# Decoder layer: selective state-space scan, WKV cross-attention, ternary feed-forward

A Trainium2 kernel in raw Bass, and a series of changes to it. Each change is traced through the code, then its result is given.

The kernel handles the batch in groups of `NB` = 4 sequences, and each group's scan takes 64 slots, 16 states times `MT` = 4 channel blocks. Each engine runs its own instruction stream; inside the slots of group g, tables such as `PE_FRONT` and `ACT_BACK` place the projections of group g+1 and the attention and feed-forward work of group g-1. In a slot the tensor engine transposes the scan input into one of two `psR` banks, VectorE scans it into a ring of four `state` buffers, GpSimd multiplies by C once per state of four slots, and the tensor engine sums into `psY`. Apart from one prologue sum that goes to `psY`, all other matmul results pass through the two `psM` banks as numbered tiles, announced by `tile_done` and released by `bank_read`. Semaphore counts that grow with g order everything, and a prologue runs the front work of group 0.

## The inputs

The reference program's inputs, by name, type and shape:

~~~text
x: float32 [16, 128, 256]
ctx_2048: float32 [16, 128, 256]
L0_attn_in_proj_w: float32 [256, 1024]
L0_attn_conv_w: float32 [512, 1, 4]
L0_attn_conv_b: float32 [512]
L0_attn_x_proj_w: float32 [512, 160]
L0_attn_dt_proj_w: float32 [128, 512]
L0_attn_dt_proj_b: float32 [512]
L0_attn_A_log: float32 [512, 16]
L0_attn_D: float32 [512]
L0_attn_out_proj_w: float32 [512, 256]
L0_xattn_w: float32 [256]
L0_xattn_u: float32 [256]
L0_ffn_weight: float32 [256, 256]
L0_ffn_bias: float32 [256]
~~~

## The kernel

This version passes the check below.

~~~python
from contextlib import ExitStack
from concourse import mybir
from concourse.alu_op_type import AluOpType as ALU
F32 = mybir.dt.float32
ACT = mybir.ActivationFunctionType
AX_X = mybir.AxisListType.X
P = 128
LN_EPS = 1e-5
TERNARY_EPS = 1e-10
ROUND_MAGIC = 12582912.0
NEG_INF = -1e38
VEC_LOADS = 8
INIT_STEPS = 10
TERN_STEPS = 9
def build_decoder(nc, x, ctxT, in_proj_w, conv_w, conv_b, x_proj_w, dt_proj_w, dt_proj_b, A_log, D_skip,
                  out_proj_w, wkv_w, wkv_u, ffn_wT, ffn_b, out):
    BATCH, T, HID = x.shape
    INTER, NSTATE = A_log.shape
    RANK = dt_proj_w.shape[0]
    KCONV = conv_w.shape[2]
    assert T == P and RANK == P
    NB = 4
    GROUPS = BATCH // NB
    TOK = NB * T
    MT = INTER // P
    CT = HID // P
    SLOTS = NSTATE * MT
    PAD = KCONV - 1
    STATE_RING, C_RING = 4, 4
    LN_VAR, LN_STEPS = 2 * NB + 1, 2 * NB + 5
    FRONT_TILES, BACK_TILES = 22, 10
    F_XNT, F_HID, F_GATE, F_DTIN, F_BC, F_BT, F_DT, F_DTUT = 0, 2, 6, 10, 11, 12, 14, 18
    B_OUT, B_KT, B_YT, B_X3T, B_FFN = 0, 2, 4, 6, 8
    PER_ITER = FRONT_TILES + BACK_TILES
    def front_tile(g, k):
        base = (0, 0) if isinstance(g, int) and g == 0 else (PER_ITER * g - BACK_TILES, PER_ITER // 2 * g - BACK_TILES // 2)
        return base[0] + k, k % 2, base[1] + k // 2
    def back_tile(g, k):
        if isinstance(g, int) and g == GROUPS - 1:
            number = GROUPS * FRONT_TILES + (GROUPS - 1) * BACK_TILES
            return number + k, k % 2, number // 2 + k // 2
        return PER_ITER * g + 2 * FRONT_TILES + k, k % 2, PER_ITER // 2 * g + FRONT_TILES + k // 2
    with ExitStack() as ctx:
        def sb(name, shape):
            return ctx.enter_context(nc.sbuf_tensor(name, shape, F32))
        def sem(name):
            return ctx.enter_context(nc.semaphore(name))
        def wait(eng, s, count):
            if not (isinstance(count, int) and count <= 0):
                eng.wait_ge(s, count)
        ident = sb("ident", [P, P])
        w_in = sb("w_in", [P, CT, 2 * INTER])
        w_x = sb("w_x", [P, MT, RANK + 2 * NSTATE])
        w_dt = sb("w_dt", [P, INTER])
        w_out = sb("w_out", [P, MT, HID])
        w_ffnT = sb("w_ffnT", [P, CT, HID])
        ffn_bias = sb("ffn_bias", [P, HID])
        taps = sb("taps", [P, MT, KCONV])
        conv_bias = sb("conv_bias", [P, MT])
        dt_bias = sb("dt_bias", [P, MT])
        skip = sb("skip", [P, MT])
        A_neg = sb("A_neg", [P, MT, NSTATE])
        decay_w = sb("decay_w", [P, CT])
        bonus_u = sb("bonus_u", [P, CT])
        decay_row = sb("decay_row", [P, CT, NB, T])
        small = sb("small", [P, 4])
        xin = sb("xin", [P, NB, HID])
        stats = [sb("stats_f", [P, NB, 6]), sb("stats_b", [P, NB, 6])]
        meanvar = [sb("meanvar_f", [P, NB, 2]), sb("meanvar_b", [P, NB, 2])]
        rstd = [sb("rstd_f", [P, 4, NB]), sb("rstd_b", [P, 4, NB])]
        xn = sb("xn", [P, NB, HID])
        xnT = sb("xnT", [P, CT, TOK])
        hidden = sb("hidden", [P, MT, NB, PAD + T])
        conv = sb("conv", [P, MT, TOK])
        u = sb("u", [P, 2, MT, TOK])
        gate = sb("gate", [P, 2, MT, TOK])
        bcT = sb("bcT", [P, TOK])
        b_col = sb("b_col", [P, 2, NB, NSTATE])
        sp_log = sb("sp_log", [P, MT, TOK])
        dt = sb("dt", [P, MT, NB, T])
        dtuT = sb("dtuT", [P, NB, INTER])
        decay = sb("decay", [P, 2, MT, NB, T])
        inT = sb("inT", [P, 2, NB, INTER])
        state = sb("state", [P, STATE_RING, MT, TOK])
        c_rep = sb("c_rep", [P, C_RING, TOK])
        x2 = sb("x2", [P, NB, HID])
        onew = sb("onew", [P, CT * TOK])[:, :]
        vT = sb("vT", [P, CT * TOK])
        oprev = sb("oprev", [P, CT * NB, T])
        pbuf = sb("pbuf", [P, 1 + CT * TOK])
        qbuf = sb("qbuf", [P, 1 + CT * TOK])
        sp_lin = conv
        dtu = sp_log
        dt_in = xn[:, 0:2, :].rearrange("p b c -> p (b c)")
        z = conv
        ex_upd = sp_log[:, :, :].rearrange("p (h c) t -> p h (c t)", h=2)
        ex_out = conv[:, :, :].rearrange("p (h c) t -> p h (c t)", h=2)
        x3T = xnT
        outb = vT[:, :].rearrange("p (b c) -> p b c", b=NB)
        w_ffn = x2[:, 0:CT, :]
        ones = vT[:, 0:P]
        def dead_gate(gp, half):
            return gate[:, gp, CT * half:CT * half + CT, :].rearrange("p c t -> p (c t)")
        def dead_u(gp, half):
            return u[:, gp, CT * half:CT * half + CT, :].rearrange("p c t -> p (c t)")
        psY = ctx.enter_context(nc.psum_tensor("psY", [P, MT, TOK], F32))
        psR = ctx.enter_context(nc.psum_tensor("psR", [P, 2, TOK], F32))
        psM = ctx.enter_context(nc.psum_tensor("psM", [P, 2, TOK], F32))
        c_dram = nc.dram_tensor("c_rows", (GROUPS, NSTATE, TOK), F32, kind="Internal").ap()
        ld = {k: sem("ld_" + k) for k in ("vec", "w_in", "w_x", "w_dt", "w_out", "w_ffn")}
        ld_x, ld_x2, ld_ctx, ld_c = sem("ld_x"), sem("ld_x2"), sem("ld_ctx"), [sem(f"ld_c{i}") for i in range(C_RING)]
        c_stored, out_stored = sem("c_stored"), sem("out_stored")
        pool_init, dve_init, a_init = sem("pool_init"), sem("dve_init"), sem("a_init")
        tern_dve, tern_pe = sem("tern_dve"), sem("tern_pe")
        tile_done = sem("tile_done")
        bank_read = [sem("bank_read0"), sem("bank_read1")]
        ln_dve, ln_act = [sem("ln_dve_f"), sem("ln_dve_b")], [sem("ln_act_f"), sem("ln_act_b")]
        xn_ok = [sem("xn_f_ok"), sem("xn_b_ok")]
        conv_ok, u_ok, sp_exp, sp_ln, dt_ok, dtu_ok = (sem("conv_ok"), sem("u_ok"), sem("sp_exp"), sem("sp_ln"),
                                                       sem("dt_ok"), sem("dtu_ok"))
        decay_ok, inT_ok, ring_ok, scan_ok, prod_ok, sum_ok = (sem("decay_ok"), sem("inT_ok"), sem("ring_ok"),
                                                              sem("scan_ok"), sem("prod_ok"), sem("sum_ok"))
        skip_ok, z_ok, omax_ok, oprev_ok = sem("skip_ok"), sem("z_ok"), sem("omax_ok"), sem("oprev_ok")
        upd_arg, upd_exp, out_arg, out_exp = sem("upd_arg"), sem("upd_exp"), sem("out_arg"), sem("out_exp")
        ev_upd_ok, ev_out_ok, p_ok, q_ok = sem("ev_upd_ok"), sem("ev_out_ok"), sem("p_ok"), sem("q_ok")
        den_ok, rec_ok, num_ok, y_ok = sem("den_ok"), sem("rec_ok"), sem("num_ok"), sem("y_ok")
        x3b_ok = sem("x3b_ok")
        x_g = x.rearrange("(g b) t c -> g t b c", b=NB)
        ctx_g = ctxT.rearrange("(c p) (g t) -> g p c t", p=P, g=GROUPS)
        out_g = out.rearrange("(g b) t c -> g t b c", b=NB)
        def tile_read(eng, tile):
            _, bank, turn = tile
            eng.wait_ge(bank_read[bank], turn + 1)
        PE_BACK = {5: [0], 6: [1], 11: [2], 12: [3], 27: [4], 28: [5], 33: [6], 34: [7], 37: [8], 38: [9]}
        PE_FRONT = {39: [0], 40: [1], 41: [2], 42: [3], 43: [4], 44: [5], 45: [6], 46: [7], 47: [8], 48: [9],
                    50: [10], 51: [11], 53: [12], 54: [13], 55: [14], 56: [15], 57: [16], 58: [17],
                    63: [18, 19, 20, 21]}
        ACT_BACK = {11: [0], 15: [1], 16: [2], 19: [3], 23: [4], 25: [5], 28: [6], 35: [7], 38: [8], 39: [9]}
        ACT_FRONT = {40: [0], 43: [1], 44: [2], 45: [3], 46: [4], 47: [5], 48: [6], 49: [7], 50: [8], 51: [9],
                     52: [10, 11], 53: [12], 58: [13], 59: [14], 60: [15], 61: [16, 17], 63: [18, 19, 20, 21]}
        DVE_BACK = {0: [0], 6: [1], 7: [2], 8: [3], 10: [4], 14: [5], 16: [6], 18: [7], 21: [8], 22: [9], 24: [10],
                    26: [11], 28: [12], 29: [13], 30: [14], 32: [15], 38: [16], 39: [17]}
        DVE_FRONT = {35: [0], 37: [1], 43: [2], 45: [3], 51: [4], 52: [5], 54: [6], 55: [7], 60: [8]}
        POOL_BACK = {0: [0], 4: [1], 5: [2], 7: [3]}
        POOL_FRONT = {14: [0]}
        SP_BACK = {9: [1]}
        SP_FRONT = {5: [0], 12: [1]}
        def pieces(table, at, piece, g):
            for k in table.get(at, []):
                piece(g, k)
        block = ctx.enter_context(nc.Block())
        @block.sync
        def _(sp):
            def front_piece(g, k):
                if k == 0:
                    wait(sp, xn_ok[0], NB * g)
                    sp.dma_start(xin[:, :, :], x_g[g]).then_inc(ld_x, 16)
                else:
                    tile_read(sp, front_tile(g, F_BC))
                    sp.dma_start(c_dram[g], bcT[NSTATE:2 * NSTATE, :]).then_inc(c_stored, 16)
            def back_piece(g, k):
                if k == 0:
                    if isinstance(g, int) and g == 0:
                        sp.wait_ge(tern_dve, TERN_STEPS)
                    else:
                        tile_read(sp, back_tile(g - 1, B_FFN + 1))
                    sp.dma_start(x2[:, :, :], x_g[g]).then_inc(ld_x2, 16)
                    wait(sp, out_stored, 2 * 16 * g)
                    sp.dma_start(vT[:, :].rearrange("p (c t) -> p c t", c=CT), ctx_g[g]).then_inc(ld_ctx, 16)
                else:
                    for h in range(2):
                        tile_read(sp, back_tile(g, B_FFN + h))
                        sp.dma_start(out_g[g][:, 2 * h:2 * h + 2], outb[:, 2 * h:2 * h + 2]).then_inc(out_stored, 16)
            def broadcast_c(g, n):
                wait(sp, prod_ok, NSTATE * g + n - C_RING + 1)
                if n == 0:
                    sp.wait_ge(c_stored, 16 * (g + 1))
                sp.dma_start(c_rep[:, n % C_RING, :], c_dram[g, n:n + 1, :].broadcast_to((P, TOK))).then_inc(ld_c[n % C_RING], 16)
            front_piece(0, 0)
            sp.dma_start(w_in[:, :, :], in_proj_w.rearrange("(k p) n -> p k n", p=P)).then_inc(ld["w_in"], 16)
            sp.dma_start(taps[:, :, :], conv_w.rearrange("(m p) a k -> p m (a k)", p=P)).then_inc(ld["vec"], 16)
            for dst, src in ((conv_bias, conv_b), (dt_bias, dt_proj_b), (skip, D_skip), (decay_w, wkv_w), (bonus_u, wkv_u)):
                sp.dma_start(dst[:, :], src).then_inc(ld["vec"], 16)
            sp.dma_start(A_neg[:, :, :], A_log.rearrange("(m p) n -> p m n", p=P)).then_inc(ld["vec"], 16)
            sp.dma_start(ffn_bias[:, :], ffn_b.rearrange("(a n) -> a n", a=1).broadcast_to((P, HID))).then_inc(ld["vec"], 16)
            sp.dma_start(w_x[:, :, :], x_proj_w.rearrange("(m p) n -> p m n", p=P)).then_inc(ld["w_x"], 16)
            sp.dma_start(w_dt[:, :], dt_proj_w).then_inc(ld["w_dt"], 16)
            sp.dma_start(w_ffn, ffn_wT.rearrange("(c p) o -> p c o", p=P)).then_inc(ld["w_ffn"], 16)
            sp.dma_start(w_out[:, :, :], out_proj_w.rearrange("(m p) n -> p m n", p=P)).then_inc(ld["w_out"], 16)
            front_piece(0, 1)
            def iteration(g, back, front):
                for n in range(NSTATE):
                    broadcast_c(g, n)
                    if back and n == 0:
                        back_piece(g - 1, 0)
                    if back:
                        pieces(SP_BACK, n, back_piece, g - 1)
                    if front:
                        pieces(SP_FRONT, n, front_piece, g + 1)
            iteration(0, False, True)
            for g in range(1, GROUPS - 1):
                iteration(g, True, True)
            iteration(GROUPS - 1, True, False)
            back_piece(GROUPS - 1, 0)
            back_piece(GROUPS - 1, 1)
            sp.wait_ge(out_stored, 2 * 16 * GROUPS)
        @block.tensor
        def _(pe):
            def open_tile(tile):
                _, bank, turn = tile
                wait(pe, bank_read[bank], turn)
                return psM[:, bank, :]
            def transpose4(ps, src):
                for i in range(4):
                    last = nc.tensor.transpose(ps[:, i * P:(i + 1) * P], src(i), ident[:, :])
                return last
            def project(ps, lhs, rhs, ksteps):
                for k in range(ksteps):
                    last = nc.tensor.matmul(ps, lhs(k), rhs(k), start=(k == 0), stop=(k == ksteps - 1))
                return last
            def front_piece(g, k):
                first = isinstance(g, int) and g == 0
                gp = g % 2
                ps = open_tile(front_tile(g, k))
                if k < F_HID:
                    pe.wait_ge(xn_ok[0], NB * (g + 1))
                    last = transpose4(ps, lambda b: xn[:, b, k * P:(k + 1) * P])
                elif k < F_DTIN:
                    if k == F_HID:
                        tile_read(pe, front_tile(g, F_XNT))
                        tile_read(pe, front_tile(g, F_XNT + 1))
                        if first:
                            pe.wait_ge(ld["w_in"], 16)
                    j = k - F_HID
                    last = project(ps, lambda c: w_in[:, c, j * P:(j + 1) * P], lambda c: xnT[:, c, :], CT)
                elif k == F_DTIN:
                    pe.wait_ge(u_ok, MT * (g + 1))
                    if first:
                        pe.wait_ge(ld["w_x"], 16)
                    last = project(ps, lambda m: w_x[:, m, 0:RANK], lambda m: u[:, gp, m, :], MT)
                elif k == F_BC:
                    last = project(ps[0:2 * NSTATE, :], lambda m: w_x[:, m, RANK:RANK + 2 * NSTATE],
                                   lambda m: u[:, gp, m, :], MT)
                elif k < F_DT:
                    tile_read(pe, front_tile(g, F_BC))
                    for i in range(2):
                        b = 2 * (k - F_BT) + i
                        last = nc.tensor.transpose(ps[:, i * NSTATE:(i + 1) * NSTATE], bcT[0:NSTATE, b * T:(b + 1) * T],
                                                   ident[0:NSTATE, 0:NSTATE])
                elif k < F_DTUT:
                    tile_read(pe, front_tile(g, F_DTIN))
                    if first:
                        pe.wait_ge(ld["w_dt"], 16)
                    m = k - F_DT
                    last = project(ps, lambda _: w_dt[:, m * P:(m + 1) * P], lambda _: dt_in, 1)
                else:
                    pe.wait_ge(dtu_ok, g + 1)
                    b = k - F_DTUT
                    last = transpose4(ps, lambda m: dtu[:, m, b * T:(b + 1) * T])
                last.then_inc(tile_done, 1)
            def back_piece(g, k):
                ps = open_tile(back_tile(g, k))
                if k < B_KT:
                    pe.wait_ge(z_ok, g + 1)
                    if isinstance(g, int) and g == 0:
                        pe.wait_ge(ld["w_out"], 16)
                    for i in range(2):
                        b = 2 * (k - B_OUT) + i
                        last = project(ps[:, i * HID:(i + 1) * HID], lambda m: z[:, m, b * T:(b + 1) * T],
                                       lambda m: w_out[:, m, :], MT)
                elif k < B_YT or B_X3T <= k < B_FFN:
                    second = k >= B_X3T
                    c = k - (B_X3T if second else B_KT)
                    pe.wait_ge(xn_ok[1], NB * (2 * g + 1 + second))
                    last = transpose4(ps, lambda b: xn[:, b, c * P:(c + 1) * P])
                elif k < B_X3T:
                    pe.wait_ge(y_ok, 3 * (g + 1))
                    h = k - B_YT
                    last = transpose4(ps, lambda i: onew[:, (i % 2) * TOK + (2 * h + i // 2) * T:
                                                         (i % 2) * TOK + (2 * h + i // 2 + 1) * T])
                else:
                    tile_read(pe, back_tile(g, B_X3T))
                    tile_read(pe, back_tile(g, B_X3T + 1))
                    for i in range(2):
                        b = 2 * (k - B_FFN) + i
                        last = project(ps[:, i * HID:(i + 1) * HID], lambda c: x3T[:, c, b * T:(b + 1) * T],
                                       lambda c: w_ffnT[:, c, :], CT)
                last.then_inc(tile_done, 1)
            def scan_input(g, n, m):
                if m == 0:
                    pe.wait_ge(inT_ok, NB * (NSTATE * g + n + 1))
                wait(pe, scan_ok, SLOTS * g + MT * n + m - 1)
                transpose4(psR[:, m % 2, :], lambda b: inT[:, n % 2, b, m * P:(m + 1) * P]).then_inc(ring_ok, 1)
            def sum_states(g, n, m):
                if m == 0:
                    pe.wait_ge(prod_ok, NSTATE * g + n + 1)
                if n == 0:
                    wait(pe, skip_ok, MT * (g - 1) + m + 1)
                last = nc.tensor.matmul(psY[:, m, :], ident[:, :], state[:, n % STATE_RING, m, :],
                                        start=(n == 0), stop=(n == NSTATE - 1))
                if m == MT - 1:
                    last.then_inc(sum_ok, 1)
            pe.wait_ge(pool_init, 2)
            for k in range(FRONT_TILES):
                front_piece(0, k)
            pe.wait_ge(tern_dve, 1)
            pe.wait_ge(dve_init, 1)
            nc.tensor.matmul(psY[:, 0, 0:P], ones, small[:, 0:1].broadcast_to((P, P)), start=True, stop=True).then_inc(tern_pe, 1)
            pe.wait_ge(tern_dve, TERN_STEPS)
            def iteration(g, back, front):
                for n in range(NSTATE):
                    for m in range(MT):
                        scan_input(g, n, m)
                        if n >= 2:
                            sum_states(g, n - 2, m)
                        if back:
                            pieces(PE_BACK, MT * n + m, back_piece, g - 1)
                        if front:
                            pieces(PE_FRONT, MT * n + m, front_piece, g + 1)
                for n in (NSTATE - 2, NSTATE - 1):
                    for m in range(MT):
                        sum_states(g, n, m)
            iteration(0, False, True)
            for g in range(1, GROUPS - 1):
                iteration(g, True, True)
            iteration(GROUPS - 1, True, False)
            for k in range(BACK_TILES):
                back_piece(GROUPS - 1, k)
        @block.scalar
        def _(act):
            def evacuate(out_ap, tile, func=ACT.Copy, view=lambda ps: ps):
                number, bank, _ = tile
                act.wait_ge(tile_done, number + 1)
                nc.scalar.activation(out_ap, view(psM[:, bank, :]), func).then_inc(bank_read[bank], 1)
            def inv_std(part, nth):
                rs = rstd[part]
                act.wait_ge(ln_dve[part], LN_STEPS * nth + LN_VAR)
                nc.scalar.activation(rs[:, 1, :], rs[:, 0, :], ACT.Ln).then_inc(ln_act[part], 1)
                act.wait_ge(ln_act[part], 2 * nth + 1)
                nc.scalar.activation(rs[:, 1, :], rs[:, 1, :], ACT.Exp, scale=-0.5).then_inc(ln_act[part], 1)
            def front_piece(g, k):
                gp = g % 2
                if k == 0:
                    inv_std(0, g)
                elif k < 3:
                    evacuate(xnT[:, k - 1, :], front_tile(g, F_XNT + k - 1))
                elif k < 7:
                    evacuate(hidden[:, k - 3, :, PAD:], front_tile(g, F_HID + k - 3),
                             view=lambda ps: ps.rearrange("p (b t) -> p b t", b=NB))
                elif k < 11:
                    m = k - 7
                    if m == 0 and not (isinstance(g, int) and g < 2):
                        tile_read(act, back_tile(g - 2, B_FFN + 1))
                    evacuate(gate[:, gp, m, :], front_tile(g, F_GATE + m), ACT.Silu)
                elif k < 13:
                    for m in (2 * (k - 11), 2 * (k - 11) + 1):
                        act.wait_ge(conv_ok, MT * KCONV * g + 2 * KCONV * (m // 2) + 2 * (KCONV - 1) + m % 2 + 1)
                        nc.scalar.activation(u[:, gp, m, :], conv[:, m, :], ACT.Silu,
                                             bias=conv_bias[:, m:m + 1]).then_inc(u_ok, 1)
                elif k < 17:
                    m = k - 13
                    number, bank, _ = front_tile(g, F_DT + m)
                    act.wait_ge(tile_done, number + 1)
                    nc.scalar.activation(sp_lin[:, m, :], psM[:, bank, :], ACT.Relu, bias=dt_bias[:, m:m + 1])
                    nc.scalar.activation(sp_log[:, m, :], psM[:, bank, :], ACT.Abs,
                                         bias=dt_bias[:, m:m + 1]).then_inc(bank_read[bank], 1)
                elif k == 17:
                    for m in (MT - 2, MT - 1):
                        tile_read(act, front_tile(g, F_DT + m))
                    nc.scalar.activation(sp_log[:, :, :], sp_log[:, :, :], ACT.Exp, scale=-1.0).then_inc(sp_exp, 1)
                    act.wait_ge(sp_exp, g + 1)
                    nc.scalar.activation(sp_log[:, :, :], sp_log[:, :, :], ACT.Ln, bias=1.0).then_inc(sp_ln, 1)
                else:
                    b = k - 18
                    evacuate(dtuT[:, b, :], front_tile(g, F_DTUT + b))
            def back_piece(g, k):
                gp = g % 2
                if k == 0:
                    inv_std(1, 2 * g)
                elif k < 3:
                    evacuate(dead_gate(gp, 0)[:, (k - 1) * TOK:k * TOK], back_tile(g, B_KT + k - 1))
                elif k == 3:
                    act.wait_ge(omax_ok, g + 1)
                    nc.scalar.activation(oprev[:, :, 1:T], dead_u(gp, 0).rearrange("p (s t) -> p s t", t=T)[:, :, 0:T - 1],
                                         ACT.Copy).then_inc(oprev_ok, 1)
                elif k == 4:
                    act.wait_ge(upd_arg, 3 * (g + 1))
                    nc.scalar.activation(ex_upd, ex_upd, ACT.Exp).then_inc(upd_exp, 1)
                elif k == 5:
                    act.wait_ge(out_arg, 5 * (g + 1))
                    nc.scalar.activation(ex_out, ex_out, ACT.Exp).then_inc(out_exp, 1)
                elif k == 6:
                    act.wait_ge(den_ok, 2 * (g + 1))
                    act.wait_ge(p_ok, g + 1)
                    act.wait_ge(q_ok, g + 1)
                    nc.scalar.activation(ex_upd[:, 0], dead_u(gp, 0), ACT.Ln).then_inc(rec_ok, 1)
                    act.wait_ge(rec_ok, 2 * g + 1)
                    nc.scalar.activation(ex_upd[:, 0], ex_upd[:, 0], ACT.Exp, scale=-1.0).then_inc(rec_ok, 1)
                elif k == 7:
                    inv_std(1, 2 * g + 1)
                else:
                    evacuate(x3T[:, k - 8, :], back_tile(g, B_X3T + k - 8))
            def decay_step(g, n, m):
                if m == 0:
                    if n == 0:
                        act.wait_ge(dt_ok, g + 1)
                    wait(act, scan_ok, MT * (NSTATE * g + n - 1))
                nc.scalar.activation(decay[:, n % 2, m, :, 1:T], dt[:, m, :, 1:T], ACT.Exp,
                                     scale=A_neg[:, m, n:n + 1]).then_inc(decay_ok, 1)
            def input_step(g, n, b):
                if b == 0:
                    if n == 0:
                        for i in range(2):
                            tile_read(act, front_tile(g, F_BT + i))
                            tile_read(act, front_tile(g, F_DTUT + 2 + i))
                    wait(act, ring_ok, MT * (NSTATE * g + n - 1))
                nc.scalar.activation(inT[:, n % 2, b, :], dtuT[:, b, :], ACT.Copy,
                                     scale=b_col[:, g % 2, b, n:n + 1]).then_inc(inT_ok, 1)
            act.wait_ge(ld["vec"], VEC_LOADS * 16)
            nc.scalar.activation(A_neg[:, :, :], A_neg[:, :, :], ACT.Exp).then_inc(a_init, 1)
            act.wait_ge(a_init, 1)
            nc.scalar.activation(A_neg[:, :, :], A_neg[:, :, :], ACT.Copy, scale=-1.0).then_inc(a_init, 1)
            act.wait_ge(a_init, 2)
            for k in range(22):
                front_piece(0, k)
            act.wait_ge(dve_init, INIT_STEPS)
            def iteration(g, back, front):
                for n in range(NSTATE):
                    for m in range(MT):
                        input_step(g, n, m)
                        decay_step(g, n, m)
                        if back:
                            pieces(ACT_BACK, MT * n + m, back_piece, g - 1)
                        if front:
                            pieces(ACT_FRONT, MT * n + m, front_piece, g + 1)
            iteration(0, False, True)
            for g in range(1, GROUPS - 1):
                iteration(g, True, True)
            iteration(GROUPS - 1, True, False)
            for k in range(10):
                back_piece(GROUPS - 1, k)
        @block.vector
        def _(dve):
            def read_tile(tile):
                number, bank, _ = tile
                dve.wait_ge(tile_done, number + 1)
                return psM[:, bank, :], bank_read[bank]
            def variances(part, nth, src):
                st, mv, done = stats[part], meanvar[part], LN_STEPS * nth
                for b in range(NB):
                    nc.vector.bn_stats(st[:, b, :], src[:, b, :]).then_inc(ln_dve[part], 1)
                for b in range(NB):
                    dve.wait_ge(ln_dve[part], done + b + 1)
                    nc.vector.bn_aggr(mv[:, b, :], st[:, b, :]).then_inc(ln_dve[part], 1)
                dve.wait_ge(ln_dve[part], done + 2 * NB)
                nc.vector.tensor_scalar(rstd[part][:, 0, :], mv[:, :, 1], LN_EPS, None, ALU.add).then_inc(ln_dve[part], 1)
            def normalise(part, nth, src):
                rs, mv, done = rstd[part], meanvar[part], LN_STEPS * nth + LN_VAR
                v, r, t, r1 = rs[:, 0, :], rs[:, 1, :], rs[:, 2, :], rs[:, 3, :]
                dve.wait_ge(ln_act[part], 2 * (nth + 1))
                nc.vector.tensor_tensor(t, r, r, ALU.mult).then_inc(ln_dve[part], 1)
                dve.wait_ge(ln_dve[part], done + 1)
                nc.vector.tensor_tensor(t, t, v, ALU.mult).then_inc(ln_dve[part], 1)
                dve.wait_ge(ln_dve[part], done + 2)
                nc.vector.tensor_scalar(t, t, -0.5, 1.5, ALU.mult, ALU.add).then_inc(ln_dve[part], 1)
                dve.wait_ge(ln_dve[part], done + 3)
                nc.vector.tensor_tensor(r1, r, t, ALU.mult).then_inc(ln_dve[part], 1)
                dve.wait_ge(ln_dve[part], done + 4)
                for b in range(NB):
                    nc.vector.tensor_scalar(xn[:, b, :], src[:, b, :], mv[:, b, 0:1], rs[:, 3, b:b + 1],
                                            ALU.subtract, ALU.mult).then_inc(xn_ok[part], 1)
            def front_piece(g, k):
                gp = g % 2
                if k == 0:
                    dve.wait_ge(ld_x, 16 * (g + 1))
                    variances(0, g, xin)
                elif k == 1:
                    if not (isinstance(g, int) and g < 2):
                        dve.wait_ge(tile_done, back_tile(g - 2, B_X3T + 1)[0] + 1)
                    normalise(0, g, xin)
                elif k < 4:
                    ms = (2 * (k - 2), 2 * (k - 2) + 1)
                    done = MT * KCONV * g + 2 * KCONV * (k - 2)
                    for j in range(KCONV):
                        for i, m in enumerate(ms):
                            src, acc = hidden[:, m, :, j:j + T], conv[:, m, :].rearrange("p (b t) -> p b t", b=NB)
                            if j == 0:
                                tile_read(dve, front_tile(g, F_HID + m))
                                op = nc.vector.tensor_scalar(acc, src, taps[:, m, 0:1], None, ALU.mult)
                            else:
                                dve.wait_ge(conv_ok, done + 2 * (j - 1) + i + 1)
                                op = nc.vector.scalar_tensor_tensor(acc, src, taps[:, m, j:j + 1], acc, ALU.mult, ALU.add)
                            op.then_inc(conv_ok, 1)
                elif k == 4:
                    ps, read = read_tile(front_tile(g, F_DTIN))
                    nc.vector.tensor_copy(dt_in, ps).then_inc(read, 1)
                elif k == 5:
                    wait(dve, c_stored, 16 * g)
                    ps, read = read_tile(front_tile(g, F_BC))
                    nc.vector.tensor_copy(bcT[0:2 * NSTATE, :], ps[0:2 * NSTATE, :]).then_inc(read, 1)
                elif k < 8:
                    ps, read = read_tile(front_tile(g, F_BT + k - 6))
                    nc.vector.tensor_copy(b_col[:, gp, 2 * (k - 6):2 * (k - 6) + 2, :].rearrange("p b n -> p (b n)"),
                                          ps[:, 0:2 * NSTATE]).then_inc(read, 1)
                else:
                    dve.wait_ge(sp_ln, g + 1)
                    wait(dve, decay_ok, SLOTS * g)
                    nc.vector.tensor_tensor(dt[:, :, :, :].rearrange("p m b t -> p m (b t)"), sp_lin[:, :, :],
                                            sp_log[:, :, :], ALU.add).then_inc(dt_ok, 1)
            def back_piece(g, k):
                gp = g % 2
                kT, omax, ev_upd, ev_out = dead_gate(gp, 0), dead_u(gp, 0), dead_u(gp, 1), dead_gate(gp, 1)
                prev = oprev[:, :, :].rearrange("p s t -> p (s t)")
                halves = [slice(c * TOK, (c + 1) * TOK) for c in range(CT)]
                if k == 0:
                    dve.wait_ge(sum_ok, NSTATE * (g + 1))
                    for m in range(MT):
                        nc.vector.scalar_tensor_tensor(z[:, m, :], u[:, gp, m, :], skip[:, m:m + 1], psY[:, m, :],
                                                       ALU.mult, ALU.add).then_inc(skip_ok, 1)
                elif k < 3:
                    h = slice(2 * (k - 1), 2 * k)
                    if k == 1:
                        dve.wait_ge(ld_x2, 16 * (g + 1))
                    ps, read = read_tile(back_tile(g, B_OUT + k - 1))
                    nc.vector.tensor_tensor(x2[:, h, :], x2[:, h, :], ps.rearrange("p (b c) -> p b c", b=2), ALU.add).then_inc(read, 1)
                elif k == 3:
                    for i in range(2):
                        tile_read(dve, back_tile(g, B_OUT + i))
                    variances(1, 2 * g, x2)
                elif k == 4:
                    normalise(1, 2 * g, x2)
                elif k == 5:
                    for i in range(CT):
                        tile_read(dve, back_tile(g, B_KT + i))
                    nc.vector.tensor_tensor_scan(omax, decay_row[:, :, :, :].rearrange("p c b t -> p (c b t)"), kT, 0.0,
                                                 ALU.add, ALU.max).then_inc(omax_ok, 1)
                elif k == 6:
                    dve.wait_ge(omax_ok, g + 1)
                    nc.vector.tensor_tensor(ex_upd[:, 1], kT, omax, ALU.subtract).then_inc(upd_arg, 1)
                    dve.wait_ge(oprev_ok, g + 1)
                    for c, h in enumerate(halves):
                        nc.vector.scalar_tensor_tensor(ex_upd[:, 0, h], prev[:, h], decay_w[:, c:c + 1], omax[:, h],
                                                       ALU.add, ALU.subtract).then_inc(upd_arg, 1)
                elif k == 7:
                    for c, h in enumerate(halves):
                        nc.vector.scalar_tensor_tensor(onew[:, h], kT[:, h], bonus_u[:, c:c + 1], prev[:, h],
                                                       ALU.add, ALU.max).then_inc(out_arg, 1)
                    for c, h in enumerate(halves):
                        dve.wait_ge(out_arg, 5 * g + c + 1)
                        nc.vector.scalar_tensor_tensor(ex_out[:, 1, h], kT[:, h], bonus_u[:, c:c + 1], onew[:, h],
                                                       ALU.add, ALU.subtract).then_inc(out_arg, 1)
                    nc.vector.tensor_tensor(ex_out[:, 0], prev, onew, ALU.subtract).then_inc(out_arg, 1)
                elif k == 8:
                    dve.wait_ge(upd_exp, g + 1)
                    nc.vector.tensor_tensor_scan(qbuf[:, 1:], ex_upd[:, 0], ex_upd[:, 1], 0.0, ALU.mult, ALU.add).then_inc(q_ok, 1)
                elif k == 9:
                    dve.wait_ge(ev_upd_ok, g + 1)
                    nc.vector.tensor_tensor_scan(pbuf[:, 1:], ex_upd[:, 0], ev_upd, 0.0, ALU.mult, ALU.add).then_inc(p_ok, 1)
                elif k == 10:
                    den, num = omax, kT
                    dve.wait_ge(out_exp, g + 1)
                    dve.wait_ge(q_ok, g + 1)
                    nc.vector.tensor_tensor(den, ex_out[:, 0], qbuf[:, 0:CT * TOK], ALU.mult).then_inc(den_ok, 1)
                    dve.wait_ge(p_ok, g + 1)
                    nc.vector.tensor_tensor(num, ex_out[:, 0], pbuf[:, 0:CT * TOK], ALU.mult).then_inc(num_ok, 1)
                    dve.wait_ge(den_ok, 2 * g + 1)
                    nc.vector.tensor_tensor(den, den, ex_out[:, 1], ALU.add).then_inc(den_ok, 1)
                    dve.wait_ge(ev_out_ok, g + 1)
                    dve.wait_ge(num_ok, 2 * g + 1)
                    nc.vector.tensor_tensor(num, num, ev_out, ALU.add).then_inc(num_ok, 1)
                elif k == 11:
                    den, num, r = omax, kT, ex_upd[:, 0]
                    dve.wait_ge(rec_ok, 2 * (g + 1))
                    nc.vector.tensor_tensor(den, den, r, ALU.mult).then_inc(y_ok, 1)
                    dve.wait_ge(num_ok, 2 * (g + 1))
                    nc.vector.tensor_tensor(num, num, r, ALU.mult).then_inc(y_ok, 1)
                    dve.wait_ge(y_ok, 3 * g + 2)
                    nc.vector.scalar_tensor_tensor(onew, den, 2.0, num, ALU.subtract, ALU.mult).then_inc(y_ok, 1)
                elif k < 14:
                    h = slice(2 * (k - 12), 2 * (k - 12) + 2)
                    ps, read = read_tile(back_tile(g, B_YT + k - 12))
                    nc.vector.tensor_tensor(x2[:, h, :], x2[:, h, :], ps.rearrange("p (b c) -> p b c", b=2),
                                            ALU.subtract).then_inc(read, 1)
                elif k == 14:
                    for i in range(2):
                        tile_read(dve, back_tile(g, B_YT + i))
                    variances(1, 2 * g + 1, x2)
                elif k == 15:
                    normalise(1, 2 * g + 1, x2)
                else:
                    h = slice(2 * (k - 16), 2 * (k - 16) + 2)
                    x3b = dead_gate(gp, 0).rearrange("p (b c) -> p b c", b=NB)
                    dve.wait_ge(x3b_ok, g + 1)
                    ps, read = read_tile(back_tile(g, B_FFN + k - 16))
                    nc.vector.tensor_tensor(outb[:, h, :], x3b[:, h, :], ps.rearrange("p (b c) -> p b c", b=2), ALU.add).then_inc(read, 1)
            def scan_step(g, n, m):
                slot = SLOTS * g + MT * n + m
                if m == 0:
                    wait(dve, sum_ok, NSTATE * g + n - STATE_RING + 1)
                dve.wait_ge(decay_ok, slot + 1)
                dve.wait_ge(ring_ok, slot + 1)
                nc.vector.tensor_tensor_scan(state[:, n % STATE_RING, m, :], decay[:, n % 2, m].rearrange("p b t -> p (b t)"),
                                             psR[:, m % 2, :], 0.0, ALU.mult, ALU.add).then_inc(scan_ok, 1)
            nc.vector.memset(ones, 1.0).then_inc(dve_init, 1)
            nc.vector.memset(hidden[:, :, :, 0:PAD].rearrange("p m b k -> p (m b) k"), 0.0).then_inc(dve_init, 1)
            nc.vector.memset(decay[:, :, :, :, 0:1].rearrange("p a m b o -> p (a m b) o"), 0.0).then_inc(dve_init, 1)
            nc.vector.memset(oprev[:, :, 0:1], NEG_INF).then_inc(dve_init, 1)
            nc.vector.memset(pbuf[:, 0:1], 0.0).then_inc(dve_init, 1)
            nc.vector.memset(qbuf[:, 0:1], 0.0).then_inc(dve_init, 1)
            nc.vector.memset(decay_row[:, :, :, :], 0.0).then_inc(dve_init, 1)
            dve.wait_ge(ld["vec"], VEC_LOADS * 16)
            dve.wait_ge(dve_init, 7)
            for c in range(CT):
                nc.vector.tensor_scalar(decay_row[:, c], decay_row[:, c], decay_w[:, c:c + 1], None, ALU.add).then_inc(dve_init, 1)
            dve.wait_ge(dve_init, 7 + CT)
            nc.vector.memset(decay_row[:, :, :, 0:1].rearrange("p c b o -> p (c b) o"), NEG_INF).then_inc(dve_init, 1)
            dve.wait_ge(dve_init, INIT_STEPS)
            for k in range(9):
                front_piece(0, k)
            dve.wait_ge(ld["w_ffn"], 16)
            nc.vector.tensor_reduce(small[:, 0:1], w_ffn.rearrange("p o i -> p (o i)"), AX_X, ALU.add,
                                    apply_absolute_value=True).then_inc(tern_dve, 1)
            dve.wait_ge(tern_pe, 1)
            nc.vector.tensor_scalar(small[:, 1:2], psY[:, 0, 0:1], 1.0 / (HID * HID), None, ALU.mult).then_inc(tern_dve, 1)
            dve.wait_ge(tern_dve, 2)
            nc.vector.tensor_scalar(small[:, 2:3], small[:, 1:2], TERNARY_EPS, None, ALU.add).then_inc(tern_dve, 1)
            dve.wait_ge(tern_dve, 3)
            nc.vector.reciprocal(small[:, 3:4], small[:, 2:3]).then_inc(tern_dve, 1)
            dve.wait_ge(tern_dve, 4)
            nc.vector.tensor_scalar(w_ffnT[:, :, :], w_ffn, small[:, 3:4], 1.0, ALU.mult, ALU.min).then_inc(tern_dve, 1)
            dve.wait_ge(tern_dve, 5)
            nc.vector.tensor_scalar(w_ffnT[:, :, :], w_ffnT[:, :, :], -1.0, ROUND_MAGIC, ALU.max, ALU.add).then_inc(tern_dve, 1)
            dve.wait_ge(tern_dve, 6)
            nc.vector.tensor_scalar(w_ffnT[:, :, :], w_ffnT[:, :, :], ROUND_MAGIC, small[:, 1:2], ALU.subtract, ALU.mult).then_inc(tern_dve, 1)
            dve.wait_ge(tern_dve, 7)
            nc.vector.tensor_tensor(w_ffnT[:, :, :], w_ffnT[:, :, :], w_ffn, ALU.subtract).then_inc(tern_dve, 1)
            dve.wait_ge(tern_dve, 8)
            nc.vector.tensor_tensor(w_ffnT[:, :, :], w_ffnT[:, :, :], w_ffn, ALU.add).then_inc(tern_dve, 1)
            def iteration(g, back, front):
                for n in range(NSTATE):
                    for m in range(MT):
                        scan_step(g, n, m)
                        if back:
                            pieces(DVE_BACK, MT * n + m, back_piece, g - 1)
                        if front:
                            pieces(DVE_FRONT, MT * n + m, front_piece, g + 1)
            iteration(0, False, True)
            for g in range(1, GROUPS - 1):
                iteration(g, True, True)
            iteration(GROUPS - 1, True, False)
            for k in range(18):
                back_piece(GROUPS - 1, k)
        @block.gpsimd
        def _(pool):
            def front_piece(g, _):
                pool.wait_ge(dt_ok, g + 1)
                pool.wait_ge(u_ok, MT * (g + 1))
                nc.gpsimd.tensor_tensor(dtu[:, :, :], dt[:, :, :, :].rearrange("p m b t -> p m (b t)"), u[:, g % 2],
                                        ALU.mult).then_inc(dtu_ok, 1)
            def back_piece(g, k):
                gp = g % 2
                if k == 0:
                    pool.wait_ge(skip_ok, MT * (g + 1))
                    nc.gpsimd.tensor_tensor(z[:, :, :], z[:, :, :], gate[:, gp], ALU.mult).then_inc(z_ok, 1)
                elif k == 1:
                    pool.wait_ge(upd_exp, g + 1)
                    pool.wait_ge(ld_ctx, 16 * (g + 1))
                    nc.gpsimd.tensor_tensor(dead_u(gp, 1), ex_upd[:, 1], vT[:, :], ALU.mult).then_inc(ev_upd_ok, 1)
                elif k == 2:
                    pool.wait_ge(out_exp, g + 1)
                    nc.gpsimd.tensor_tensor(dead_gate(gp, 1), ex_out[:, 1], vT[:, :], ALU.mult).then_inc(ev_out_ok, 1)
                else:
                    for i in range(2):
                        tile_read(pool, back_tile(g, B_YT + i))
                    nc.gpsimd.tensor_tensor(dead_gate(gp, 0).rearrange("p (b c) -> p b c", b=NB), x2[:, :, :],
                                            ffn_bias[:, :].rearrange("p (o c) -> p o c", o=1).broadcast_to((P, NB, HID)),
                                            ALU.add).then_inc(x3b_ok, 1)
            def product_step(g, n):
                pool.wait_ge(scan_ok, MT * (NSTATE * g + n + 1))
                pool.wait_ge(ld_c[n % C_RING], 16 * (NSTATE // C_RING * g + n // C_RING + 1))
                s = state[:, n % STATE_RING]
                nc.gpsimd.tensor_tensor(s, s, c_rep[:, n % C_RING:n % C_RING + 1, :].broadcast_to((P, MT, TOK)),
                                        ALU.mult).then_inc(prod_ok, 1)
            nc.gpsimd.memset(ident[:, :], 0.0).then_inc(pool_init, 1)
            pool.wait_ge(pool_init, 1)
            nc.gpsimd.affine_select(out=ident[:, :], in_=ident[:, :], compare_op=ALU.not_equal, fill=1.0, base=0,
                                    pattern=[[-1, P]], channel_multiplier=1).then_inc(pool_init, 1)
            front_piece(0, 0)
            def iteration(g, back, front):
                for n in range(NSTATE):
                    product_step(g, n)
                    if back:
                        pieces(POOL_BACK, n, back_piece, g - 1)
                    if front:
                        pieces(POOL_FRONT, n, front_piece, g + 1)
            iteration(0, False, True)
            for g in range(1, GROUPS - 1):
                iteration(g, True, True)
            iteration(GROUPS - 1, True, False)
            for k in range(4):
                back_piece(GROUPS - 1, k)
_INS = ["x", "ctx_2048", "L0_attn_in_proj_w", "L0_attn_conv_w", "L0_attn_conv_b", "L0_attn_x_proj_w",
        "L0_attn_dt_proj_w", "L0_attn_dt_proj_b", "L0_attn_A_log", "L0_attn_D", "L0_attn_out_proj_w",
        "L0_xattn_w", "L0_xattn_u", "L0_ffn_weight", "L0_ffn_bias"]
_VECTORS = ["L0_attn_conv_b", "L0_attn_dt_proj_b", "L0_attn_D", "L0_xattn_w", "L0_xattn_u"]
def kernel(**inputs):
    import numpy as np
    from concourse import bacc
    from concourse.bass_utils import run_bass_kernel_spmd
    nc = bacc.Bacc("TRN2", target_bir_lowering=False, num_devices=1)
    arrays, args = {}, []
    for name in _INS:
        a = np.asarray(inputs[name])
        if name == "ctx_2048":
            a = a.transpose(2, 0, 1).reshape(a.shape[2], -1)
        elif name == "L0_ffn_weight":
            a = a.T
        elif name in _VECTORS:
            a = a.reshape(-1, P).T
        a = np.ascontiguousarray(a)
        arrays[f"in_{name}"] = a
        args.append(nc.dram_tensor(f"in_{name}", a.shape, mybir.dt.from_np(a.dtype), kind="ExternalInput").ap())
    shape = tuple(inputs["x"].shape)
    args.append(nc.dram_tensor("out_0", shape, F32, kind="ExternalOutput").ap())
    build_decoder(nc, *args)
    r = run_bass_kernel_spmd(nc, [arrays], core_ids=[0])
    return r.results[0]["out_0"]
~~~

## The check

Each version is built for the chip and then run in the instruction-level simulator with its race detector on. The run must end, and the outputs must be finite and agree with the reference within bounds. A version can fail by a data race (a PSUM bank conflict among them), a semaphore race, a deadlock, NaN or inf, wrong values, a read of memory that it has not written, or a refusal by the build. The simulator fills memory that was never written with NaN and refuses most reads of bytes that still belong to an earlier tile.

## Change 1, to the kernel above

~~~diff
--- before.py
+++ after.py
@@ -134,7 +134,7 @@
         PE_BACK = {5: [0], 6: [1], 11: [2], 12: [3], 27: [4], 28: [5], 33: [6], 34: [7], 37: [8], 38: [9]}
         PE_FRONT = {39: [0], 40: [1], 41: [2], 42: [3], 43: [4], 44: [5], 45: [6], 46: [7], 47: [8], 48: [9],
                     50: [10], 51: [11], 53: [12], 54: [13], 55: [14], 56: [15], 57: [16], 58: [17],
-                    63: [18, 19, 20, 21]}
+                    62: [18, 19], 63: [20, 21]}
         ACT_BACK = {11: [0], 15: [1], 16: [2], 19: [3], 23: [4], 25: [5], 28: [6], 35: [7], 38: [8], 39: [9]}
         ACT_FRONT = {40: [0], 43: [1], 44: [2], 45: [3], 46: [4], 47: [5], 48: [6], 49: [7], 50: [8], 51: [9],
                      52: [10, 11], 53: [12], 58: [13], 59: [14], 60: [15], 61: [16, 17], 63: [18, 19, 20, 21]}
~~~

The change makes the tensor engine issue `front_piece` 18 and 19, the first two `dtu` transposes, one slot earlier, at 62, while 20 and 21 stay at 63. Two things are to be checked: whether `dtu_ok` can reach its count with `scan_input` for slot 63 still unissued, and whether the `psM` banks those two transposes open are released by `bank_read` without anything the tensor engine issues later.

Slot 62 of group g is `n` 15, `m` 2. The next group's `dtu_ok` comes from GpSimd after `product_step` 14, which needs `scan_ok` 64g+60, and after `u_ok` and `dt_ok`. ScalarE raises `u_ok` at slots 52 and 53. VectorE adds `dt` after scan 60, once `sp_ln` is raised and `decay_ok` is 64(g+1). ScalarE raises `sp_ln` in piece 17 at slot 61, from tiles the tensor engine issues at slots 55 to 58. Decays 61 to 63 have no wait of their own, because `decay_step` and `input_step` wait only at `m == 0`. Neither scan 61 nor `scan_input` 63 is in this chain, so `dtu_ok` is reached.

Piece 18 opens bank 0, last held by tile 16, which ScalarE piece 15 reads at slot 60. Piece 19 opens bank 1, last held by tile 17, read by piece 16 at slot 61. ScalarE reads 18 and 19 at its own slot 63, which frees the banks for 20 and 21. `scan_input` 63 needs `scan_ok` 64g+62, which VectorE supplies after the `dt` addition.

Verdict: it passes the check.

Result: the version passed the check.

## Change 2, to the kernel above

~~~diff
--- before.py
+++ after.py
@@ -142,7 +142,7 @@
                     26: [11], 28: [12], 29: [13], 30: [14], 32: [15], 38: [16], 39: [17]}
         DVE_FRONT = {35: [0], 37: [1], 43: [2], 45: [3], 51: [4], 52: [5], 54: [6], 55: [7], 60: [8]}
         POOL_BACK = {0: [0], 4: [1], 5: [2], 7: [3]}
-        POOL_FRONT = {14: [0]}
+        POOL_FRONT = {15: [0]}
         SP_BACK = {9: [1]}
         SP_FRONT = {5: [0], 12: [1]}
         def pieces(table, at, piece, g):
~~~

The change moves the GpSimd `front_piece`, which computes `dtu` for the next group, from after `product_step` 14 to after `product_step` 15. Two things are to be checked: whether `dt`, `u` and `sp_log` keep the contents this multiply needs until it has run, and whether every scan that `product_step` 15 waits for through `scan_ok` can finish while the tensor engine waits on `dtu_ok`.

VectorE piece 8 writes the next group's `dt` and then raises `dt_ok`, having finished with `sp_log`; its next write of `dt` is at slot 60 of the following iteration. ScalarE writes the `u` half of group g+1 at slots 52 and 53, and the following iteration's back work uses the half of group g. The next writer of `sp_log` is VectorE back piece 6, at slot 16 of that iteration. Scan 0 of that iteration needs `ring_ok` 64(g+1)+1, from a transpose issued behind the `dtu` transposes. The Trainium skill page "TensorE: Matmul & The Clock Gate" states that MATMULs complete in program order, so the multiply and its readers are over. All contents hold.

`product_step` 15 needs `scan_ok` 64g+64. The tensor engine meets `dtu_ok` at slot 63 after `scan_input` 63, which needs only `scan_ok` 64g+62, so `ring_ok` reaches 64g+64. ScalarE issues decay 63 ahead of its pieces 18 to 21. `sum_ok` 16g+12, needed for `n` 15, was raised at slot 55. Scans 61 to 63 therefore finish, and GpSimd proceeds to `dtu`.

Verdict: it passes the check.

Result: the version passed the check.

## Change 3, to the kernel above

This one passes the check and is taken as given; some later changes start from it.

~~~diff
--- before.py
+++ after.py
@@ -116,7 +116,7 @@
         bank_read = [sem("bank_read0"), sem("bank_read1")]
         ln_dve, ln_act = [sem("ln_dve_f"), sem("ln_dve_b")], [sem("ln_act_f"), sem("ln_act_b")]
         xn_ok = [sem("xn_f_ok"), sem("xn_b_ok")]
-        conv_ok, u_ok, sp_exp, sp_ln, dt_ok, dtu_ok = (sem("conv_ok"), sem("u_ok"), sem("sp_exp"), sem("sp_ln"),
+        conv_ok, gate_ok, u_ok, sp_exp, sp_ln, dt_ok, dtu_ok = (sem("conv_ok"), sem("gate_ok"), sem("u_ok"), sem("sp_exp"), sem("sp_ln"),
                                                        sem("dt_ok"), sem("dtu_ok"))
         decay_ok, inT_ok, ring_ok, scan_ok, prod_ok, sum_ok = (sem("decay_ok"), sem("inT_ok"), sem("ring_ok"),
                                                               sem("scan_ok"), sem("prod_ok"), sem("sum_ok"))
~~~

## Change 4, on top of change 1

~~~diff
--- before.py
+++ after.py
@@ -142,7 +142,7 @@
                     26: [11], 28: [12], 29: [13], 30: [14], 32: [15], 38: [16], 39: [17]}
         DVE_FRONT = {35: [0], 37: [1], 43: [2], 45: [3], 51: [4], 52: [5], 54: [6], 55: [7], 60: [8]}
         POOL_BACK = {0: [0], 4: [1], 5: [2], 7: [3]}
-        POOL_FRONT = {14: [0]}
+        POOL_FRONT = {15: [0]}
         SP_BACK = {9: [1]}
         SP_FRONT = {5: [0], 12: [1]}
         def pieces(table, at, piece, g):
~~~

The change moves the GpSimd `front_piece`, which produces `dtu`, from after `product_step` 14 to after `product_step` 15, with the tensor engine's `dtu` transposes split over slots 62 and 63. Two things are to be checked: whether the `scan_ok` count `product_step` 15 needs is reachable while the tensor engine waits on `dtu_ok` at slot 62, and whether `dt` and `u` stay intact until the multiply.

Take group 0. GpSimd now reaches `front_piece(1, 0)` only behind `product_step(0, 15)`, whose wait on `scan_ok` is `MT * (NSTATE * g + n + 1)` = 64. The tensor engine at slot 62 issues `scan_input` 62, which brings `ring_ok` to 63. It then enters piece 18 for group 1 and waits for `dtu_ok` at 2; the prologue has raised it to 1. `scan_input` 63 stands behind that wait in the same stream.

VectorE adds `dt` after scan 60, runs scans 61 and 62, and at scan 63 waits for `ring_ok` 64 against 63. `scan_ok` therefore stays at 63, and GpSimd cannot pass `product_step` 15. The circle is closed: the tensor engine waits for `dtu_ok` from GpSimd, GpSimd waits for scan 63 from VectorE, and VectorE waits for `scan_input` 63 from the tensor engine.

The operands are not at fault. `dt` is next written at slot 60 of iteration 1, and the group 1 half of `u` has no writer in iteration 1, so both would be intact. The multiply is simply never reached.

Verdict: it deadlocks.

Result: the version deadlocked.

~~~text
DeadlockException: Deadlock detected!
simulate(): machine quiescent with 18 timeline(s) still parked — deadlock:
  Core 0: DVE waits for PE, PE waits for PL, PL waits for DVE.
  Core 0: DVE is stuck at I-3964 (TensorScalarPtr, kernel.py:602): ring_ok (Sem137) is 63 and must be >= 64. PE I-827 (Matmult, kernel.py:215) would add 1, but comes 12 instructions after I-813, where PE is stuck; 192 more instructions w
~~~

## Change 5, to the kernel above

~~~diff
--- before.py
+++ after.py
@@ -421,7 +421,7 @@
             act.wait_ge(a_init, 1)
             nc.scalar.activation(A_neg[:, :, :], A_neg[:, :, :], ACT.Copy, scale=-1.0).then_inc(a_init, 1)
             act.wait_ge(a_init, 2)
-            for k in range(22):
+            for k in range(17):
                 front_piece(0, k)
             act.wait_ge(dve_init, INIT_STEPS)
             def iteration(g, back, front):
~~~

The change shortens the ScalarE prologue for group 0 from 22 calls of `front_piece` to 17, leaving the piece numbering as it was. Two things are to be checked: whether `sp_ln` still receives the group 0 increment that the vector engine's `dt` addition waits for, and whether the group 0 `F_DTUT` tiles are still copied into `dtuT` and counted in `bank_read`.

The only line that raises `sp_ln` is in ScalarE's `elif k == 17:` branch. `for k in range(17):` calls pieces 0 to 16, so group 0 never gets it; `61: [16, 17]` in `ACT_FRONT` calls it for group 1. VectorE's prologue reaches `front_piece(0, 8)` and waits for `sp_ln` at 1 against 0. `dt_ok` stays 0, so GpSimd's `front_piece(0, 0)` waits and `dtu_ok` stays 0. The tensor engine waits for `dtu_ok` 1 before the transposes of tile 18.

The `F_DTUT` tiles are evacuated by pieces 18 to 21, which the prologue also drops. ScalarE moves on to `iteration(0, False, True)`, where `input_step(0, 0, 0)` calls `tile_read` on `F_DTUT + 2`, tile 20: bank 0, turn 10, a wait for `bank_read[0]` at 11. Even tiles 0 to 16 have supplied 9. The missing two are tiles 18 and 20, which only ScalarE's own uncalled pieces would count.

ScalarE thus stops in slot 0, and its next `sp_ln` increment is behind it at slot 61. All four compute engines stay parked.

Verdict: it deadlocks.

Result: the version deadlocked.

~~~text
DeadlockException: Deadlock detected!
simulate(): machine quiescent with 23 timeline(s) still parked — deadlock:
  core 0 I-2634: parked on SemWait { wait: SyncWait { sync_type: semaphore, id: 121, ant_name: Some("bank_read0"), wait_mode: sem_ge_imm, wait_value: Some(11), wait_reg: None }, receive_overhead_ns: 4 }
  core 0 I-318: parked on DeviceAcquire { device: Engine { engine: PE, component: WAIT_STAGE }, role: OTHER, parts: DeviceParts { mask: 65535, mode: 0 } }
  core 0 I-318: parked on SemWait { wait: SyncWait { sync_type: semaphore, id: 134, ant_name: Some("dtu_ok"), wait_mode: sem_ge_imm, wait_value: Some(1), wait_reg: None }, receive_overhead_ns: 29 }
  core 0 I-319: parked on DeviceAcquire { device: Engine { engine: PE, component: WAIT_STAGE }, role: OTHER, parts: DeviceParts { mask: 65535, mode: 0 } }
[cut]
~~~

## Change 6, on top of change 3

~~~diff
--- before.py
+++ after.py
@@ -136,11 +136,11 @@
                     50: [10], 51: [11], 53: [12], 54: [13], 55: [14], 56: [15], 57: [16], 58: [17],
                     63: [18, 19, 20, 21]}
         ACT_BACK = {11: [0], 15: [1], 16: [2], 19: [3], 23: [4], 25: [5], 28: [6], 35: [7], 38: [8], 39: [9]}
-        ACT_FRONT = {40: [0], 43: [1], 44: [2], 45: [3], 46: [4], 47: [5], 48: [6], 49: [7], 50: [8], 51: [9],
-                     52: [10, 11], 53: [12], 58: [13], 59: [14], 60: [15], 61: [16, 17], 63: [18, 19, 20, 21]}
+        ACT_FRONT = {40: [0], 43: [1], 44: [2], 45: [3], 46: [4], 47: [5], 48: [6], 52: [7], 58: [8], 59: [9], 60: [10],
+                     61: [11, 12], 63: [13, 14, 15, 16]}
         DVE_BACK = {0: [0], 6: [1], 7: [2], 8: [3], 10: [4], 14: [5], 16: [6], 18: [7], 21: [8], 22: [9], 24: [10],
                     26: [11], 28: [12], 29: [13], 30: [14], 32: [15], 38: [16], 39: [17]}
-        DVE_FRONT = {35: [0], 37: [1], 43: [2], 45: [3], 51: [4], 52: [5], 54: [6], 55: [7], 60: [8]}
+        DVE_FRONT = {35: [0], 37: [1], 43: [2], 45: [3, 4], 46: [5], 47: [6], 48: [7], 51: [8], 52: [9], 54: [10], 55: [11], 60: [12]}
         POOL_BACK = {0: [0], 4: [1], 5: [2], 7: [3]}
         POOL_FRONT = {14: [0]}
         SP_BACK = {9: [1]}
@@ -347,31 +347,29 @@
                 elif k < 7:
                     evacuate(hidden[:, k - 3, :, PAD:], front_tile(g, F_HID + k - 3),
                              view=lambda ps: ps.rearrange("p (b t) -> p b t", b=NB))
-                elif k < 11:
-                    m = k - 7
-                    if m == 0 and not (isinstance(g, int) and g < 2):
-                        tile_read(act, back_tile(g - 2, B_FFN + 1))
-                    evacuate(gate[:, gp, m, :], front_tile(g, F_GATE + m), ACT.Silu)
-                elif k < 13:
-                    for m in (2 * (k - 11), 2 * (k - 11) + 1):
+                elif k == 7:
+                    for m in (MT - 2, MT - 1):
+                        tile_read(act, front_tile(g, F_GATE + m))
+                    nc.scalar.activation(gate[:, gp], gate[:, gp], ACT.Silu).then_inc(gate_ok, 1)
+                    for m in range(MT):
                         act.wait_ge(conv_ok, MT * KCONV * g + 2 * KCONV * (m // 2) + 2 * (KCONV - 1) + m % 2 + 1)
                         nc.scalar.activation(u[:, gp, m, :], conv[:, m, :], ACT.Silu,
                                              bias=conv_bias[:, m:m + 1]).then_inc(u_ok, 1)
-                elif k < 17:
-                    m = k - 13
+                elif k < 12:
+                    m = k - 8
                     number, bank, _ = front_tile(g, F_DT + m)
                     act.wait_ge(tile_done, number + 1)
                     nc.scalar.activation(sp_lin[:, m, :], psM[:, bank, :], ACT.Relu, bias=dt_bias[:, m:m + 1])
                     nc.scalar.activation(sp_log[:, m, :], psM[:, bank, :], ACT.Abs,
                                          bias=dt_bias[:, m:m + 1]).then_inc(bank_read[bank], 1)
-                elif k == 17:
+                elif k == 12:
                     for m in (MT - 2, MT - 1):
                         tile_read(act, front_tile(g, F_DT + m))
                     nc.scalar.activation(sp_log[:, :, :], sp_log[:, :, :], ACT.Exp, scale=-1.0).then_inc(sp_exp, 1)
                     act.wait_ge(sp_exp, g + 1)
                     nc.scalar.activation(sp_log[:, :, :], sp_log[:, :, :], ACT.Ln, bias=1.0).then_inc(sp_ln, 1)
                 else:
-                    b = k - 18
+                    b = k - 13
                     evacuate(dtuT[:, b, :], front_tile(g, F_DTUT + b))
             def back_piece(g, k):
                 gp = g % 2
@@ -421,7 +419,7 @@
             act.wait_ge(a_init, 1)
             nc.scalar.activation(A_neg[:, :, :], A_neg[:, :, :], ACT.Copy, scale=-1.0).then_inc(a_init, 1)
             act.wait_ge(a_init, 2)
-            for k in range(22):
+            for k in range(17):
                 front_piece(0, k)
             act.wait_ge(dve_init, INIT_STEPS)
             def iteration(g, back, front):
@@ -491,16 +489,22 @@
                                 dve.wait_ge(conv_ok, done + 2 * (j - 1) + i + 1)
                                 op = nc.vector.scalar_tensor_tensor(acc, src, taps[:, m, j:j + 1], acc, ALU.mult, ALU.add)
                             op.then_inc(conv_ok, 1)
-                elif k == 4:
+                elif k < 8:
+                    m = k - 4
+                    if m == 0 and not (isinstance(g, int) and g < 2):
+                        tile_read(dve, back_tile(g - 2, B_FFN + 1))
+                    ps, read = read_tile(front_tile(g, F_GATE + m))
+                    nc.vector.tensor_copy(gate[:, gp, m, :], ps).then_inc(read, 1)
+                elif k == 8:
                     ps, read = read_tile(front_tile(g, F_DTIN))
                     nc.vector.tensor_copy(dt_in, ps).then_inc(read, 1)
-                elif k == 5:
+                elif k == 9:
                     wait(dve, c_stored, 16 * g)
                     ps, read = read_tile(front_tile(g, F_BC))
                     nc.vector.tensor_copy(bcT[0:2 * NSTATE, :], ps[0:2 * NSTATE, :]).then_inc(read, 1)
-                elif k < 8:
-                    ps, read = read_tile(front_tile(g, F_BT + k - 6))
-                    nc.vector.tensor_copy(b_col[:, gp, 2 * (k - 6):2 * (k - 6) + 2, :].rearrange("p b n -> p (b n)"),
+                elif k < 12:
+                    ps, read = read_tile(front_tile(g, F_BT + k - 10))
+                    nc.vector.tensor_copy(b_col[:, gp, 2 * (k - 10):2 * (k - 10) + 2, :].rearrange("p b n -> p (b n)"),
                                           ps[:, 0:2 * NSTATE]).then_inc(read, 1)
                 else:
                     dve.wait_ge(sp_ln, g + 1)
~~~

The change moves the `gate` evacuation from ScalarE to VectorE copies, applies Silu in place in one ScalarE instruction, and renumbers both engines' front pieces. Two things are to be checked: whether the group 0 prologues of both engines run every renumbered `front_piece` that other engines wait for, and whether the in-place Silu on `gate` is ordered before GpSimd reads it, given where `gate_ok` is used.

VectorE's renumbered `front_piece` has 13 pieces: 4 to 7 copy `gate`, 8 fills `dt_in`, 9 fills `bcT`, 10 and 11 fill `b_col`, 12 adds `dt`. ScalarE has 17, and `for k in range(17):` runs them all. VectorE's prologue still reads `for k in range(9):` and stops after piece 8, so nothing reads the group 0 `F_BC` tile.

That tile is 11: bank 1, turn 5. Before tile 12 the tensor engine calls `tile_read(pe, front_tile(g, F_BC))`, a wait for `bank_read[1]` at 6; tiles 1, 3, 5, 7 and 9 supply 5. VectorE goes on to `dve.wait_ge(tern_pe, 1)`, but the matmul that raises `tern_pe` follows all 22 front pieces of the tensor engine. VectorE's later bank 1 reads stand behind that wait, so the two engines hold each other. ScalarE joins at tile 14, waiting for `tile_done` 15 against 12.

`gate_ok` is raised by the Silu and waited on nowhere; GpSimd's read of `gate` names only `skip_ok`. That read first occurs in `iteration(1, …)`, which is never reached.

Verdict: it deadlocks.

Result: the version deadlocked.

~~~text
DeadlockException: Deadlock detected!
simulate(): machine quiescent with 25 timeline(s) still parked — deadlock:
  core 0 I-2614: parked on SemWait { wait: SyncWait { sync_type: semaphore, id: 120, ant_name: Some("tile_done"), wait_mode: sem_ge_imm, wait_value: Some(15), wait_reg: None }, receive_overhead_ns: 8 }
  core 0 I-2615: parked on DeviceAcquire { device: Engine { engine: Activation, component: WAIT_STAGE }, role: OTHER, parts: DeviceParts { mask: 65535, mode: 0 } }
  core 0 I-2617: parked on DeviceAcquire { device: Engine { engine: Activation, component: WAIT_STAGE }, role: OTHER, parts: DeviceParts { mask: 65535, mode: 0 } }
  core 0 I-2618: parked on DeviceAcquire { device: Engine { engine: Activation, component: WAIT_STAGE }, role: OTHER, parts: DeviceParts { mask: 65535, mode: 0 } }
[cut]
~~~

## Change 7, on top of change 3

~~~diff
--- before.py
+++ after.py
@@ -136,11 +136,11 @@
                     50: [10], 51: [11], 53: [12], 54: [13], 55: [14], 56: [15], 57: [16], 58: [17],
                     63: [18, 19, 20, 21]}
         ACT_BACK = {11: [0], 15: [1], 16: [2], 19: [3], 23: [4], 25: [5], 28: [6], 35: [7], 38: [8], 39: [9]}
-        ACT_FRONT = {40: [0], 43: [1], 44: [2], 45: [3], 46: [4], 47: [5], 48: [6], 49: [7], 50: [8], 51: [9],
-                     52: [10, 11], 53: [12], 58: [13], 59: [14], 60: [15], 61: [16, 17], 63: [18, 19, 20, 21]}
+        ACT_FRONT = {40: [0], 43: [1], 44: [2], 45: [3], 46: [4], 47: [5], 48: [6], 52: [7], 58: [8], 59: [9], 60: [10],
+                     61: [11, 12], 63: [13, 14, 15, 16]}
         DVE_BACK = {0: [0], 6: [1], 7: [2], 8: [3], 10: [4], 14: [5], 16: [6], 18: [7], 21: [8], 22: [9], 24: [10],
                     26: [11], 28: [12], 29: [13], 30: [14], 32: [15], 38: [16], 39: [17]}
-        DVE_FRONT = {35: [0], 37: [1], 43: [2], 45: [3], 51: [4], 52: [5], 54: [6], 55: [7], 60: [8]}
+        DVE_FRONT = {35: [0], 37: [1], 43: [2], 45: [3, 4], 46: [5], 47: [6], 48: [7], 51: [8], 52: [9], 54: [10], 55: [11], 60: [12]}
         POOL_BACK = {0: [0], 4: [1], 5: [2], 7: [3]}
         POOL_FRONT = {14: [0]}
         SP_BACK = {9: [1]}
@@ -347,13 +347,11 @@
                 elif k < 7:
                     evacuate(hidden[:, k - 3, :, PAD:], front_tile(g, F_HID + k - 3),
                              view=lambda ps: ps.rearrange("p (b t) -> p b t", b=NB))
-                elif k < 11:
-                    m = k - 7
-                    if m == 0 and not (isinstance(g, int) and g < 2):
-                        tile_read(act, back_tile(g - 2, B_FFN + 1))
-                    evacuate(gate[:, gp, m, :], front_tile(g, F_GATE + m), ACT.Silu)
-                elif k < 13:
-                    for m in (2 * (k - 11), 2 * (k - 11) + 1):
+                elif k == 7:
+                    for m in (MT - 2, MT - 1):
+                        tile_read(act, front_tile(g, F_GATE + m))
+                    nc.scalar.activation(gate[:, gp], gate[:, gp], ACT.Silu).then_inc(gate_ok, 1)
+                    for m in range(MT):
                         act.wait_ge(conv_ok, MT * KCONV * g + 2 * KCONV * (m // 2) + 2 * (KCONV - 1) + m % 2 + 1)
                         nc.scalar.activation(u[:, gp, m, :], conv[:, m, :], ACT.Silu,
                                              bias=conv_bias[:, m:m + 1]).then_inc(u_ok, 1)
@@ -421,7 +419,7 @@
             act.wait_ge(a_init, 1)
             nc.scalar.activation(A_neg[:, :, :], A_neg[:, :, :], ACT.Copy, scale=-1.0).then_inc(a_init, 1)
             act.wait_ge(a_init, 2)
-            for k in range(22):
+            for k in range(17):
                 front_piece(0, k)
             act.wait_ge(dve_init, INIT_STEPS)
             def iteration(g, back, front):
@@ -491,10 +489,16 @@
                                 dve.wait_ge(conv_ok, done + 2 * (j - 1) + i + 1)
                                 op = nc.vector.scalar_tensor_tensor(acc, src, taps[:, m, j:j + 1], acc, ALU.mult, ALU.add)
                             op.then_inc(conv_ok, 1)
-                elif k == 4:
+                elif k < 8:
+                    m = k - 4
+                    if m == 0 and not (isinstance(g, int) and g < 2):
+                        tile_read(dve, back_tile(g - 2, B_FFN + 1))
+                    ps, read = read_tile(front_tile(g, F_GATE + m))
+                    nc.vector.tensor_copy(gate[:, gp, m, :], ps).then_inc(read, 1)
+                elif k == 8:
                     ps, read = read_tile(front_tile(g, F_DTIN))
                     nc.vector.tensor_copy(dt_in, ps).then_inc(read, 1)
-                elif k == 5:
+                elif k == 9:
                     wait(dve, c_stored, 16 * g)
                     ps, read = read_tile(front_tile(g, F_BC))
                     nc.vector.tensor_copy(bcT[0:2 * NSTATE, :], ps[0:2 * NSTATE, :]).then_inc(read, 1)
~~~

The change moves the `gate` evacuation to VectorE copies, leaves ScalarE one in-place Silu, and renumbers front pieces in both engines' tables and some `front_piece` branches. Two things are to be checked: whether each number in `DVE_FRONT` selects its intended branch, the `b_col` copies and `dt` addition included, and whether the VectorE prologue runs every group 0 piece the other engines wait for.

In VectorE's `front_piece`, `elif k < 8:` now takes 4 to 7 for the `gate` copies, then come 8 and 9. The later `elif k < 8:` that fills `b_col` can no longer be entered, and 10, 11 and 12 all fall into `else:`. `DVE_FRONT` would therefore run the `dt` addition three times per group and never copy `b_col`.

VectorE's prologue is still `for k in range(9):`, pieces 0 to 8. Group 0 would get neither the `bcT` copy nor a `dt` addition. Both places are faulty, but the vector block stands after the scalar block in the code, and these bodies are Python that runs while the kernel is built.

The scalar block breaks first. Its `front_piece` gained `elif k == 7:` for the Silu and all four `u` blocks, while the next branch is still `elif k < 17:` with `m = k - 13`. The prologue's `for k in range(17):` passes `k` = 8, so `m` = -5. `sp_lin[:, m, :]` indexes `conv`, whose second axis has `MT` = 4 entries, 0 to 3. The slice is invalid, and building stops there before any instruction runs.

Verdict: the build refuses it.

Result: the version was refused by the build.

~~~text
IndexError: index -5 for dimension 1 is out of range [0, 4) for [128, 4, 512]. Note bass does not support negative indexing.
  line 729, in kernel: build_decoder(nc, *args)
  line 329, in build_decoder: @block.scalar
  line 423, in _: front_piece(0, k)
  line 362, in front_piece: nc.scalar.activation(sp_lin[:, m, :], psM[:, bank, :], ACT.Relu, bias=dt_bias[:, m:m + 1])
~~~
